# A change to a kernel

A Trainium2 kernel in Tile. Each change is traced through the code before it is run; then its result is given, and at the end why.

## The reference

~~~python
import numpy as np
import jax
import jax.numpy as jnp
def _softmax(x, axis=-1):
    return jax.nn.softmax(x, axis=axis)
def _gelu(x):
    return jax.nn.gelu(x, approximate=True)
def _silu(x):
    return jax.nn.silu(x)
def _sigmoid(x):
    return jax.nn.sigmoid(x)
def _layernorm(x, axis=-1, eps=1e-05):
    m = jnp.mean(x, axis=axis, keepdims=True)
    v = jnp.var(x, axis=axis, keepdims=True)
    return (x - m) / jnp.sqrt(v + eps)
def _scatter_add(tgt, idx, src, axis=0):
    return tgt.at[idx].add(src)
def _segment_sum(src, seg, n):
    return jax.ops.segment_sum(src, seg, n)
kernel_name = 'mk_gnn_resnorm_d1_gnn_r16_4ca5b6'
def setup_inputs(seed: int=0):
    np.random.seed(seed)
    _w = jnp.asarray
    def _rec_inputs():
        import jax
        import jax.numpy as jnp
        _gk = jax.random.key(seed)
        x = -0.0002221 + 1 * jax.random.normal(jax.random.fold_in(_gk, 1), (3125, 768), jnp.float32)
        _s = jax.random.randint(jax.random.fold_in(_gk, 2), (25000,), 0, 3125, jnp.int32)
        _d = jax.random.randint(jax.random.fold_in(_gk, 3), (25000,), 0, 3125, jnp.int32)
        _loop = jnp.arange(3125, dtype=jnp.int32)
        src = jnp.concatenate([_s, _d, _loop])
        dst = jnp.concatenate([_d, _s, _loop])
        _o = jnp.argsort(dst, stable=True)
        src = src[_o]
        dst = dst[_o]
        edge_type_3 = jax.random.randint(jax.random.fold_in(_gk, 12), (53125,), 0, 3, jnp.int32)
        return (x, src, dst, edge_type_3)
    x, src, dst, edge_type_3 = _rec_inputs()
    def _L0_gnn_setup():
        import jax, jax.numpy as jnp
        import numpy as np
        NEG_SLOPE = 0.2
        EPS = 1e-16
        N_NODES = 2048
        N_EDGES = 10000
        DIM = 768
        HEADS1 = 4
        OUT1 = DIM // HEADS1
        HEADS2 = 1
        OUT2 = DIM
        N_REL = 3
        def rgat_conv(x, W, q, k, b, src, dst, etype, heads, out_ch, n_nodes):
            xr = jnp.einsum('nd,rdf->rnf', x, W)
            oi = xr[etype, dst]
            oj = xr[etype, src]
            qi = oi @ q
            kj = oj @ k
            alpha = jax.nn.leaky_relu(qi + kj, NEG_SLOPE)
            m = jax.ops.segment_max(alpha, dst, num_segments=n_nodes)
            e = jnp.exp(alpha - m[dst])
            z = jax.ops.segment_sum(e, dst, num_segments=n_nodes)
            a = e / (z[dst] + EPS)
            msg = (a[:, :, None] * oj.reshape(-1, heads, out_ch)).reshape(-1, heads * out_ch)
            out = jax.ops.segment_sum(msg, dst, num_segments=n_nodes)
            return out + b
        key = jax.random.key(seed)
        ks = jax.random.split(key, 12)
        s = 0.02
        return {'x': jax.random.normal(ks[0], (N_NODES, DIM), dtype=jnp.float32), 'edge_index': jax.random.randint(ks[1], (2, N_EDGES), 0, N_NODES, dtype=jnp.int64), 'edge_type': jax.random.randint(ks[2], (N_EDGES,), 0, N_REL, dtype=jnp.int64), 'W1': jax.random.normal(ks[3], (N_REL, DIM, HEADS1 * OUT1), dtype=jnp.float32) * s, 'q1': jax.random.normal(ks[4], (HEADS1 * OUT1, HEADS1), dtype=jnp.float32) * s, 'k1': jax.random.normal(ks[5], (HEADS1 * OUT1, HEADS1), dtype=jnp.float32) * s, 'b1': jnp.zeros((HEADS1 * OUT1,), dtype=jnp.float32), 'W2': jax.random.normal(ks[6], (N_REL, DIM, HEADS2 * OUT2), dtype=jnp.float32) * s, 'q2': jax.random.normal(ks[7], (HEADS2 * OUT2, HEADS2), dtype=jnp.float32) * s, 'k2': jax.random.normal(ks[8], (HEADS2 * OUT2, HEADS2), dtype=jnp.float32) * s, 'b2': jnp.zeros((HEADS2 * OUT2,), dtype=jnp.float32)}
    _L0_gnn_all = _L0_gnn_setup()
    _L0_gnn_in = {k: v for k, v in _L0_gnn_all.items() if k in ('W1', 'q1', 'k1', 'b1', 'W2', 'q2', 'k2', 'b2')}
    del _L0_gnn_all
    return {'x': x, 'src': src, 'dst': dst, 'edge_type_3': edge_type_3, 'L0_gnn_W1': _L0_gnn_in['W1'], 'L0_gnn_q1': _L0_gnn_in['q1'], 'L0_gnn_k1': _L0_gnn_in['k1'], 'L0_gnn_b1': _L0_gnn_in['b1'], 'L0_gnn_W2': _L0_gnn_in['W2'], 'L0_gnn_q2': _L0_gnn_in['q2'], 'L0_gnn_k2': _L0_gnn_in['k2'], 'L0_gnn_b2': _L0_gnn_in['b2']}
def reference(x, src, dst, edge_type_3, L0_gnn_W1, L0_gnn_q1, L0_gnn_k1, L0_gnn_b1, L0_gnn_W2, L0_gnn_q2, L0_gnn_k2, L0_gnn_b2):
    import jax
    import jax.numpy as jnp
    def _L0_gnn_ref(x, edge_index, edge_type, W1, q1, k1, b1, W2, q2, k2, b2):
        import jax, jax.numpy as jnp
        import numpy as np
        NEG_SLOPE = 0.2
        EPS = 1e-16
        N_NODES = 2048
        N_EDGES = 10000
        DIM = 768
        HEADS1 = 4
        OUT1 = DIM // HEADS1
        HEADS2 = 1
        OUT2 = DIM
        N_REL = 3
        def rgat_conv(x, W, q, k, b, src, dst, etype, heads, out_ch, n_nodes):
            xr = jnp.einsum('nd,rdf->rnf', x, W)
            oi = xr[etype, dst]
            oj = xr[etype, src]
            qi = oi @ q
            kj = oj @ k
            alpha = jax.nn.leaky_relu(qi + kj, NEG_SLOPE)
            m = jax.ops.segment_max(alpha, dst, num_segments=n_nodes)
            e = jnp.exp(alpha - m[dst])
            z = jax.ops.segment_sum(e, dst, num_segments=n_nodes)
            a = e / (z[dst] + EPS)
            msg = (a[:, :, None] * oj.reshape(-1, heads, out_ch)).reshape(-1, heads * out_ch)
            out = jax.ops.segment_sum(msg, dst, num_segments=n_nodes)
            return out + b
        src, dst = (edge_index[0], edge_index[1])
        n = x.shape[0]
        h = rgat_conv(x, W1, q1, k1, b1, src, dst, edge_type, HEADS1, OUT1, n)
        h = jax.nn.elu(h)
        out = rgat_conv(h, W2, q2, k2, b2, src, dst, edge_type, HEADS2, OUT2, n)
        return out
    edge_index = jnp.stack([src, dst])
    x = _layernorm(x + _L0_gnn_ref(x, edge_index, edge_type_3, L0_gnn_W1, L0_gnn_q1, L0_gnn_k1, L0_gnn_b1, L0_gnn_W2, L0_gnn_q2, L0_gnn_k2, L0_gnn_b2), axis=-1)
    return x
_drawn_inputs = setup_inputs
def setup_inputs(seed=0):
    import zlib
    import numpy as np
    out = dict(_drawn_inputs(seed))
    spreads = {'L0_gnn_b1': (0.0, 0.1), 'L0_gnn_b2': (0.0, 0.1)}
    factors = {'L0_gnn_W1': 2.93, 'L0_gnn_q1': 8.0, 'L0_gnn_k1': 8.0, 'L0_gnn_q2': 8.0, 'L0_gnn_k2': 8.0}
    for name, (base, spread) in spreads.items():
        noise = np.random.default_rng([zlib.crc32(name.encode()), seed]).standard_normal(out[name].shape)
        drawn = base * np.exp(spread * noise) if base else spread * noise
        out[name] = jnp.asarray(drawn.astype(out[name].dtype))
    for name, factor in factors.items():
        out[name] = (out[name] * factor).astype(out[name].dtype)
    return out
~~~

## The kernel

This version passes the check below. Parts that the changes do not touch are left out, as marked.

~~~python
from contextlib import ExitStack
import concourse.bass as bass
import concourse.tile as tile
from concourse import mybir
from concourse._compat import with_exitstack
from concourse.masks import make_identity
F32 = mybir.dt.float32
F32R = mybir.dt.float32r
F16 = mybir.dt.float16
BF = mybir.dt.bfloat16
I32 = mybir.dt.int32
AF = mybir.ActivationFunctionType
# ... lines 13 to 17 left out
P = 128
# ... lines 19 to 26 left out
SL = 17
# ... lines 28 to 31 left out
SHIFT = 40
WINDOW = ((0, 3), (0,), (0,), (0,), (0, 1), (0, 1), (1,), (1,), (1, 2), (1, 2), (2,), (2,), (2, 3), (2, 3), (3,), (3,),
          (3,))
ROUNDS = ((0, 8), (4, 12), (2, 6, 10, 15), (5, 13), (1, 9, 14), (3, 7, 11, 16))
# ... lines 36 to 50 left out
):
# ... lines 52 to 55 left out
    NB = (N + P - 1) // P
# ... lines 57 to 62 left out
    EP = 125
# ... lines 64 to 68 left out
    LL = FRONT + E + BACK
    NK = (NB - 1) * SL + SLF
    V, S, G, T = nc.vector, nc.scalar, nc.gpsimd, nc.tensor
    OOB = float(1 << 20)
    dram = ctx.enter_context(tc.tile_pool(name="fdram", bufs=1, space=DRAM))
    keep = ctx.enter_context(tc.tile_pool(name="keep", bufs=1))
    first_rows = {0: 0, 1: 1, 2: 2}
    ed_d = dram.tile([4, LL], F32, name="ed_d")
# ... lines 77 to 86 left out
    G.iota(row, pattern=[[1, P]], base=0, channel_multiplier=0, allow_small_or_imprecise_dtypes=True)
    col = keep.tile([P, 1], F32, name="fcol")
    G.iota(col, pattern=[[0, 1]], base=0, channel_multiplier=1, allow_small_or_imprecise_dtypes=True)
# ... lines 90 to 100 left out
    after = keep.tile([P, 1], F32, name="after")
    V.tensor_single_scalar(after, col, float(SHIFT), op=ALU.is_equal)
# ... lines 103 to 122 left out
    class Buffers:
        def __init__(self):
            w = [("W", i) for i in range(R * DT)]
            self.waiting = w[:10] + [("x", 0)] + w[10:] + [("x", b) for b in range(1, NB)]
            self.spare = list(range(6)) + [7]
            self.at = {}
        def __getitem__(self, key):
            t = share[self.at[key]]
# ... lines 131 to 134 left out
        def free(self, *key):
            self.spare.append(self.at.pop(key))
            self.go()
        def go(self):
            while self.waiting and self.spare:
                key = self.waiting.pop(0)
                self.at[key] = self.spare.pop(0)
# ... lines 142 to 144 left out
                elif kind == "x":
                    n = min(P, N - i * P)
                    nc.sync.dma_start(self[key][:n], x[i * P:i * P + n, :])
    def prepare(work, bank, wide, half):
# ... lines 149 to 168 left out
        store(ed_d[1], dB)
        G.dma_start(ed_d[:, :FRONT], front)
        n = BACK // FRONT
        G.dma_start(ed_d[:, FRONT + E:].rearrange("r (c k) -> r c k", c=n),
# ... lines 173 to 180 left out
        store(ed_d[0], rx)
        yield
        win = wide[:EP, :ET + P]
        c = ed_d[1:2, FRONT:FRONT + 1]
# ... lines 185 to 188 left out
        store(ed_d[2], tf)
# ... lines 190 to 209 left out
        store(ed_d[3], df)
# ... lines 211 to 225 left out
    def split_parts(work, pts, w, name="t"):
        parts = []
        for i, pt in enumerate(pts):
            H, L = (work.tile([P, 2, w if name != "t" else 2 * P], F32R, name=f"{name}{s}{i}",
                              bufs=2 if name == "t" else 1) for s in "HL")
            S.copy(H[:, :, :w], pt[:, :, :w])
# ... lines 232 to 242 left out
    def weights_kq(buf, work, psum, bank, kqr, wk, kqs, wH, wL, nodes, more):
# ... lines 244 to 248 left out
        def turn(m):
            raw = [buf["W", 2 * m + c] for c in range(2)]
            pts = transposes(psum, raw)
            for c in range(2):
# ... lines 253 to 255 left out
                S.copy(hi, raw[c])
# ... lines 257 to 259 left out
        def product(m, parts):
# ... lines 261 to 264 left out
            S.copy(sm[:16], pk[:16, :2 * P])
# ... lines 266 to 292 left out
    def nodes_kq(buf, pre, work, psum, bank, wk, kqs, wH, wL, qq, more, edges_ready):
# ... lines 294 to 304 left out
        def product(m, parts):
# ... lines 306 to 309 left out
            S.copy(sm[:48, :w], pk[:48])
            return sm
        def place(m, sm):
# ... lines 313 to 319 left out
            S.copy(g[:, :nb], pb[:, :48 * nb].rearrange("p (c k) -> p c k", c=nb))
# ... lines 321 to 329 left out
        def first(i):
# ... lines 331 to 346 left out
            S.copy(o.rearrange("p (h f) -> p h f", h=H1)[:, 2 * c:2 * c + 2, :F1],
# ... lines 348 to 365 left out
        for m in range(1, NCH + 2):
            if m >= NCH:
                place(m - 2, prod.pop(m - 2))
            elif m > 1:
# ... lines 370 to 378 left out
    def base(b):
        return SLF + (b - 1) * SL if b else 0
# ... lines 381 to 384 left out
    def rounds(b):
        return [[j for j in r if j < slots(b)] for r in ROUNDS]
    regs = {}
# ... lines 388 to 400 left out
    def start(b, into):
        if b == 0:
            return 0
        if b not in into:
            into[b] = nc.sync.value_load(starts[0:1, 0, b:b + 1], min_val=0, max_val=E)
        return into[b]
# ... lines 407 to 410 left out
    def at(t, rw, off, ap, s):
        c = t[rw:rw + 1, bass.ds(s + (FRONT + off), 1)]
        return bass.AP(tensor=c.tensor, offset=c.offset, ap=ap)
# ... lines 414 to 417 left out
    def c_load(work, b):
        r0 = start(b, regs)
        n = slots(b)
        nx = work.tile([P, 1], F32, name="nx", bufs=1)
        nc.sync.dma_start(nx, at(ed_d, 1, n * P, [[0, P], [1, 1]], r0))
        dw = work.tile([SL, P], F32, name="dw", bufs=1)
        nc.sync.dma_start(dw[:n], at(ed_d, 1, 0, [[P, n], [1, P]], r0))
        c_st[b] = nx, dw
    def a_load(pre, b):
        s = a_st[b] = {}
        r0 = start(b, regs)
        s["T"] = edge_rows[b % 2]
        nc.sync.dma_start(s["T"][:3 * (SL + 1)], at(ed_d, 0, -SHIFT, [[LL, 3], [P, SL + 1], [1, P]], r0))
    def a_load2(work, b):
        s = a_st[b]
        r0 = start(b, regs)
        s["sT"] = work.tile([P, CAP], BF, name="sT", bufs=2)
        nc.sync.dma_start(s["sT"][:, SHIFT:], at(dr_d, 0, 0, [[0, P], [1, CAP - SHIFT]], r0))
        nc.sync.dma_start(s["sT"][:, :SHIFT], at(dr_d, 0, slots(b) * P - SHIFT, [[0, P], [1, SHIFT]], r0))
        s["q"] = work.tile([P, H1 * R * 3], BF, name="q1", bufs=2)
        nc.sync.dma_start(s["q"], nodes(b, q1_d))
# ... lines 439 to 449 left out
    def segments(at, end, every):
        while at < end:
            n = min(end, (at // every + 1) * every) - at
            yield (*divmod(at, every), n)
            at += n
    def phase1(pre, work, psum, wH, wL, qq):
# ... lines 456 to 465 left out
        def a_window(b):
            s = st[b]
            s["f"] = work.tile([H1 * (SL + 1), 3 * P + 1], F32, name="w", bufs=2)
            nc.sync.dma_start(s["f"], at(ed_d, 3, -P - 1 - SHIFT, [[P, SL + 1], [0, H1], [1, 3 * P + 1]],
                                             start(b, regs)))
# ... lines 471 to 477 left out
        def a_index2(b):
            pT = st[b]["pi"]
            c = SL + 1
            p3 = pT[:SHIFT, :3 * c].rearrange("p (r k) -> p r k", r=3)
# ... lines 482 to 552 left out
        def a_alpha(b):
# ... lines 554 to 559 left out
            V.tensor_copy(s["al"][:SHIFT, slots(b) + 1, :], s["al"][:SHIFT, 1, :])
# ... lines 561 to 567 left out
        def a_scan(b):
# ... lines 569 to 576 left out
            S.activation(s["e"], s["e"], AF.Exp)
# ... lines 578 to 580 left out
        def a_put(b):
            p = st.pop(b)["pa"][:, 3 * P:3 * P + HS].rearrange("p (j h) -> p j h", h=H1)
            V.tensor_copy(pall[:, b], p[:, :SL])
            V.tensor_copy(pall[:SHIFT, b, 0, :], p[:SHIFT, slots(b)])
# ... lines 585 to 587 left out
        spare = {NB - 2: dict(name="kq2", bufs=1), NB - 1: dict(name="w2hl", bufs=1)}
        def d_turn(b):
            xr = xs.pop(b)
            xt[b] = work.tile([P, 2, DT, P], F32R, **spare.get(b, dict(name="xT", bufs=2)))
# ... lines 592 to 596 left out
        def d_split(b):
            xr, p3 = st.pop(("x", b))
            xT = xt[b].rearrange("p s (c t) n -> p s c (t n)", c=2)
            S.copy(xT[:, 0], p3)
# ... lines 601 to 629 left out
        def d_row(b, f, n, po):
            got = 0
            for r, at, m in segments(f, f + n, D):
                if at == 0:
# ... lines 634 to 639 left out
                for h, at_, k in segments(at, at + m, F1):
                    if at_ == 0 and k == F1 and h % 2 == 0 and at + m >= (h + 2) * F1:
                        S.copy(o.rearrange("p (h f) -> p h f", h=H1)[:, h:h + 2, :F1],
                               po[:, got:got + 2 * F1].rearrange("p (h f) -> p h f", h=2))
                    elif not (at_ == 0 and k == F1 and h % 2 and at <= (h - 1) * F1):
                        S.copy(o[:, h * CW + at_:h * CW + at_ + k], po[:, got:got + k])
                    got += k
                if b >= GB and r == R - 1 or at + m == D:
                    c = 0
                    if b >= GB and r == R - 1:
                        c = at // F1 * CW + at % F1
                    e = RW if at + m == D else c + m // F1 * CW + m % F1
# ... lines 652 to 664 left out
        def w_split(i):
# ... lines 666 to 668 left out
            S.copy(hl[:, 0, :], w)
# ... lines 670 to 696 left out
        def even_gather(done, m):
            while asked and done * NE >= COLS * STEPS * (base(asked[0][0]) + asked[0][1] + 8 - AHEAD):
# ... lines 699 to 703 left out
        def a_loads(b):
            a_load(pre, b)
        def c_loads(b):
            c_load(work, b)
        def a_loads2(b):
            a_load2(work, b)
# ... lines 710 to 712 left out
        NE = base(NB - LATE)
# ... lines 714 to 720 left out
        turn = [base(b) * STEPS // NE for b in range(NB - LATE)]
# ... lines 722 to 724 left out
        for b in range(1, NB):
            more = {1: 3, 2: 2}.get(b, 0)
            for d, f in chain:
# ... lines 728 to 732 left out
                elif b < NB - LATE:
# ... lines 734 to 743 left out
        for b in reversed(range(NB)):
            for d, f in steps:
# ... lines 746 to 749 left out
                elif d == -9:
# ... lines 751 to 762 left out
        for n in range(max(ev) + 1):
# ... lines 764 to 788 left out
            elif b == 2 + R * DT and i == 0:
# ... lines 790 to 800 left out
    def phase2(work, psum, wH, wL):
# ... lines 802 to 811 left out
        blk = {}
# ... lines 813 to 822 left out
        def l_load(b):
            t = work.tile([P, D], F32, name="y", bufs=1)[:HS]
            late["f"], late["e"] = t[:, :3 * P + 1], t[:, 3 * P + 1:4 * P + 1]
            nc.sync.dma_start(late["f"], at(ed_d, 3, -P - 1 - SHIFT, [[P, SL + 1], [0, H1], [1, 3 * P + 1]],
                                             start(b, regs)))
        def l_alpha(b):
# ... lines 829 to 831 left out
            V.tensor_copy(al[:SHIFT, SL + 1, :], al[:SHIFT, 1, :])
# ... lines 833 to 837 left out
        def l_scan(b):
# ... lines 839 to 845 left out
            S.activation(e, e, AF.Exp)
        def l_back(b):
            T.transpose(late["pa"][:, 3 * P:3 * P + HS], late["e"], ident[:HS, :HS])
        def l_put(b):
            p = late["pa"][:, 3 * P:3 * P + HS].rearrange("p (j h) -> p j h", h=H1)
            V.tensor_copy(pall[:, b], p[:, :SL])
            V.tensor_copy(pall[:SHIFT, b, 0, :], p[:SHIFT, SL])
# ... lines 853 to 868 left out
        def sums(k):
            b, j = in_turn(k)
            n = [i for i, r in enumerate(rounds(b)) if r[-1] == j]
            batch = [x for x in (BATCHES if b else [[m] for m in range(len(ROUNDS))]) if n and n[0] == x[-1]]
# ... lines 873 to 900 left out
        def e_x(b):
            s = blk[b]
            s["ey"] = work.tile([P, D], F32, name="ey", bufs=1)
            S.activation(s["ey"], s["y"], AF.Exp)
# ... lines 905 to 908 left out
        def e_first(b):
# ... lines 910 to 919 left out
            for h in range(H1):
# ... lines 921 to 923 left out
                if h % 2:
                    f = slice(h // 2 * HALF, (h // 2 + 1) * HALF)
                    S.activation(ey[:, f], y[:, f], AF.Exp)
            busy(14)
            for c in range(2):
# ... lines 929 to 933 left out
                S.copy(hT[:, 0, c], pt[:, c, :3 * P])
# ... lines 935 to 947 left out
        def e_s(b):
# ... lines 949 to 951 left out
            S.copy(hT[:, 0], p3)
# ... lines 953 to 975 left out
        def d_row(b, p):
# ... lines 977 to 979 left out
            if p == 0:
                s["rows"] = nodes(b, tab2.rearrange("(n r) f -> n r f", r=R))
                s["q"] = work.tile([P, R], F32, name="q2", bufs=2)
                s["k"] = work.tile([P, R], F32, name="k2", bufs=2)
                V.tensor_copy(s["q"], po[:, :R])
                V.tensor_copy(s["k"], po[:, R:KQ])
            for r, at, m in segments(max(f, KQ) - KQ, f + n - KQ, D):
                o = rows[r]
                if at == 0 and r > 0:
                    V.tensor_copy(o[:, 0:1], s["k"][:, R - 1 - r:R - r])
                a = 1 if at == 0 and r == 0 else 0
                got = KQ + r * D + at - f
                S.copy(o[:, 1 + at - a:1 + at + m], po[:, got - a:got + m])
                last = b == NB - 1 and r == R - 1
                if last or at + m == D:
                    c = 1 + at if last and at else 0
                    e = RW if at + m == D else 1 + at + m
                    nc.sync.dma_start(s["rows"][:, r, c:e], o[:, c:e])
        def d_q(b):
            split3([q2s[:, b, :, i] for i in range(3)], blk[b]["q"], work, [P, R])
        ev = {}
        def when(k, f, *a):
            ev.setdefault(k, []).append((f, a))
        LAG = 5
        first = SLF + LAG - 1
        for i, b in enumerate(order):
            e = SLF + i * SL + LAG
            if i > 0:
                for d, f in ((1, e_y), (2, e_x), (3, e_h), (6, e_t), (8, e_s), (8, e_s2)):
                    when(e + d, f, b)
            e += 12
            for m in range(6 * R):
                k = e + m * SL // (6 * R) if i else first + 5 + m * (SL + 9) // (6 * R)
                when(k, d_part, b, m)
                for p, (f, n) in enumerate(PIECES):
                    if m < (f + n) * 6 * R / WW <= m + 1:
                        when(k + 1, d_row, b, p)
            when(e + 2 + SL, d_q, b)
        at_key = {base(2 + i // KEYS) + KEY_AT[i % KEYS]: [key_] for i, key_ in enumerate(keys)}
        for i in range(LATE):
            e = base(2 + (SL * (i + 1) - 1) // KEYS + 2) + LAG
            for d, f in ((8, l_load), (9, l_alpha), (9, l_max), (12, l_scan), (13, l_back), (16, l_put)):
                when(e + d, f, NB - LATE + i)
        for k in range(max(ev) + 1):
            if k < NK:
                gather(k)
            for i in at_key.get(k, ()):
                key(*i)
            if 0 <= k - LAG < NK:
                sums(k - LAG)
            if k == first:
                e_first(order[0])
            if 0 <= k - LAG + 2 < NK:
                high(k - LAG + 2)
            for f, a in ev.get(k, []):
                f(*a)
            if k == NK + LAG:
                for b in range(len(xbs)):
                    x_load3(b)
    def x_load3(b):
        nc.sync.dma_start(xbs[b % len(xbs)], nodes(b, xb_d))
    def phase3(work, psum):
        xbs.append(work.tile([P, D], F32, name="xb3", bufs=1))
        x_load3(len(xbs) - 1)
        NG = 44
        gs = work.tile([P, NG, RW], F32, name="G", bufs=1)
        als = [work.tile([P, SL + 3], F32, name=f"al2_{i}", bufs=1) for i in range(2)]
        for t in als:
            V.memset(t, 0.0)
        blk = {}
        st = {}
        whole_dep = mybir.DependencyInfo(mybir.DependencyClass.Sync, mybir.DependencyReason.DATA)
        stored = []
        landed = {}
        one = work.tile([1, P], BF, name="one", bufs=1)
        V.memset(one, 1.0)
        PLACES = [(j, w[0]) for j, w in enumerate(WINDOW)] + [(j, w[-1]) for j, w in enumerate(WINDOW) if len(w) > 1]
        assert [j for j, _ in PLACES[SL:]] == [0, 4, 5, 8, 9, 12, 13]
        dl_p = psum.tile([P, 512], F32, name="dl_p", bufs=1)[:, :NB * SL].rearrange("p (b j) -> p b j", j=SL)
        V.tensor_copy(dl_p, dl[:, :, :SL])
# ... lines 1060 to 1070 stand in the diff
        def a_spread(b, i):
            s = blk[b]
            if i == 0:
                s["sT"] = work.tile([P, CAP], BF, name="sT", bufs=1)
            n = min(4, SL - 4 * i) * P
            bc = psum.tile([P, 512], F32, name="bc", bufs=1)
            T.matmul(bc[:, :n], one, s["d"][:, 4 * i * P:4 * i * P + n], start=True, stop=True)
            s["bc", i] = bc, n
        def a_spread2(b, i):
            s = blk[b]
            bc, n = s["bc", i]
            V.tensor_scalar(s["sT"][:, 4 * i * P:4 * i * P + n], bc[:, :n], cols[:, b:b + 1], None, op0=ALU.is_equal)
        def a_q(b):
            s = blk[b]
            s["oh"] = work.tile([P, SL, R * 3], F32, name="oh", bufs=2)
            V.tensor_tensor(s["oh"], rel[:, b, :, None].to_broadcast([P, SL, R * 3]),
                            rel3.rearrange("p r s -> p (r s)")[:, None, :].to_broadcast([P, SL, R * 3]),
                            op=ALU.is_equal)
        def a_q2(b):
            s = blk[b]
            nq = R * 3
            pq = s["pq"] = psum.tile([P, 512], F32, name="pq", bufs=1)
            for j in range(SL):
                T.matmul(pq[:, j * nq:(j + 1) * nq], s["sT"][:, j * P:(j + 1) * P],
                         q2s[:, b].rearrange("p r s -> p (r s)"), start=True, stop=True)
        def a_q3(b):
            s = blk[b]
            oh = s["oh"]
            V.tensor_mul(oh, oh, s["pq"][:, :SL * R * 3].rearrange("p (j k) -> p j k", j=SL))
            s["qe"] = work.tile([P, SL], F32, name="qe", bufs=2)
            V.tensor_reduce(s["qe"], oh, AX.X, ALU.add)
        def a_alpha(b):
            s = blk[b]
            a = work.tile([P, SL], F32, name="a", bufs=2)
            i = 0
            while i < slots(b):
                c = (base(b) + i) % NG
                n = min(slots(b) - i, NG - c)
                V.tensor_add(a[:, i:i + n], s["qe"][:, i:i + n], gs[:, c:c + n, 0])
                i += n
            if i < SL:
                V.tensor_copy(a[:, i:], s["qe"][:, i:])
            al = als[b % 2]
            V.scalar_tensor_tensor(al[:, 1:SL + 1], a, NEG_SLOPE, a, op0=ALU.mult, op1=ALU.max)
            V.tensor_copy(al[:SHIFT, slots(b) + 1:slots(b) + 2], al[:SHIFT, 1:2])
        def a_turn(b):
            pa = blk[b]["pa"] = psum.tile([P, 512], F32, name="pa", bufs=1)
            for c in range(3):
                T.transpose(pa[:SL + 1, c * P:(c + 1) * P], als[b % 2][:, c:c + SL + 1], ident)
        def a_scan(b):
            s = blk[b]
            pa, f = s["pa"], s["f"]
            F = work.tile([SL + 1, 3 * P], F32, name="F", bufs=1)
            V.tensor_tensor_scan(F, f[:, 0:3 * P], pa[:SL + 1, :3 * P], -3e38, op0=ALU.add, op1=ALU.max)
            B = work.tile([SL + 1, 2 * P], F32, name="B", bufs=1)
            V.tensor_tensor_scan(B[:, ::-1], f[:, P + 1:3 * P + 1][:, ::-1], F[:, P:3 * P][:, ::-1], -3e38,
                                 op0=ALU.add, op1=ALU.max)
            s["e"] = work.tile([SL + 1, P], F32, name="e", bufs=2)
            V.tensor_sub(s["e"], pa[:SL + 1, P:2 * P], B[:, :P])
        def a_exp(b):
            e = blk[b]["e"]
            S.activation(e, e, AF.Exp)
        def a_back(b):
            s = blk[b]
            T.transpose(s["pa"][:, 3 * P:3 * P + SL + 1], s["e"], ident[:SL + 1, :SL + 1])
        def a_put(b):
            s = blk[b]
            s["p"] = work.tile([P, SL], F32, name="p2", bufs=3)
            V.tensor_copy(s["p"], s["pa"][:, 3 * P:3 * P + SL])
            k = 3 * P + slots(b)
            V.tensor_copy(s["p"][:SHIFT, 0:1], s["pa"][:SHIFT, k:k + 1])
        def marks(b):
            o = blk[b]["marks"] = work.tile([P, len(PLACES), 32], F32, name="marks", bufs=2)
            a = 0
            while a < len(PLACES):
                e, (j, t) = a, PLACES[a]
                while e < len(PLACES) and PLACES[e] == (j + e - a, t):
                    e += 1
                V.tensor_tensor(o[:, a:e, :], row[:, None, 32 * t:32 * t + 32].to_broadcast([P, e - a, 32]),
                                dl_p[:, b, j:j + e - a, None].to_broadcast([P, e - a, 32]), op=ALU.is_equal)
                a = e
        def weigh(b):
# ... lines 1153 to 1155 left out
            V.tensor_copy(pa[:SHIFT, 3 * P:3 * P + 1], pa[:SHIFT, k:k + 1])
# ... lines 1157 to 1163 left out
        def sums(b, n):
# ... lines 1165 to 1168 left out
            for c in range(2):
                for j, t in o:
# ... lines 1171 to 1173 left out
                    m = T.matmul(acc[32 * t:32 * t + 32, c, :HALF + c], blk[b]["marks"][:, PLACES.index((j, t)), :],
                             gs[:, (base(b) + j) % NG, 1 + c * HALF:][:, :HALF + c], start=(j == u[0]), stop=(j == u[-1]))
# ... lines 1176 to 1190 left out
            assert twos == [0, 4, 5, 8, 9, 12, 13]
            for o, q in ((one1, p[:, :, None].to_broadcast([P, SL, 32])),
                         (one2[:, 1:].rearrange("p (a c) f -> p a c f", c=2),
                          p[:, 4:16].rearrange("p (a c) -> p a c", c=4)[:, :, :2, None].to_broadcast([P, 3, 2, 32])),
                         (one2[:, 0], p[:, 0:1].to_broadcast([P, 32]))):
                V.tensor_tensor(o, o, q, op=ALU.mult)
        def busy(n):
            bc = psum.tile([P, 512], F32, name="bc", bufs=1)
            for _ in range(n):
                T.matmul(bc[:, :P], ident, ident, start=True, stop=True)
        def sums_last(c):
            b = NB - 1
            acc = psum.tile([P, 2, 512], F32, name="acc", bufs=2)
            blk[b]["acc", c] = acc
            f, n = ((0, FIRST), (FIRST, 512))[c]
            o = [(j, t) for r in rounds(b) for j in r for t in WINDOW[j]]
            for j, t in o:
                u = [x for x, y in o if y == t]
                T.matmul(acc[32 * t:32 * t + 32, 0, :n], place(j, t), gs[:, (base(b) + j) % NG, 1 + f:1 + f + n],
                         start=(j == u[0]), stop=(j == u[-1]))
        def e_last(c):
            s = blk[NB - 1]
            acc = s["acc", c][:, 0]
            f, n = ((0, FIRST), (FIRST, D - FIRST))[c]
            if c == 1:
                s["rz"] = work.tile([P, 1], F32, name="rz", bufs=2)
                V.tensor_scalar(s["rz"], acc[:, n:n + 1], EPS, None, op0=ALU.add)
                V.reciprocal(s["rz"], s["rz"])
                s["y"] = xbs[(NB - 1) % len(xbs)]
                s["stats"] = work.tile([P, 2, V.BN_STATS_DIM], F32, name="stats", bufs=2)
            y = s["y"][:, f:f + n]
            V.scalar_tensor_tensor(y, acc[:, :n], s["rz"], y, op0=ALU.mult, op1=ALU.add)
            V.bn_stats(s["stats"][:, c, :], y)
        def windows():
            lim = work.tile([P, 2, SL], F32, name="lim", bufs=1)
            for j in range(SL):
                V.memset(lim[:, 0, j:j + 1], 32.0 * WINDOW[j][0])
                V.memset(lim[:, 1, j:j + 1], 32.0 * WINDOW[j][-1] + 32.0)
            V.memset(lim[:, 1, 0:1], 32.0 * WINDOW[0][0] + 32.0)
            V.memset(lim[:SHIFT, 0, 0:1], 32.0 * WINDOW[0][-1])
            V.memset(lim[:SHIFT, 1, 0:1], 32.0 * WINDOW[0][-1] + 32.0)
            own = work.tile([P, NB], F32, name="own3", bufs=1)
            V.tensor_sub(own, n_all[:, 1:NB + 1], n_all[:, :NB])
            v = [work.tile([P, NB, SL], BF, name=f"v{i}", bufs=1) for i in range(2)]
            d = dl[:, :, :SL]
            V.tensor_tensor(v[0], d, lim[:, 0, None, :].to_broadcast([P, NB, SL]), op=ALU.is_ge)
            V.tensor_tensor(v[1], d, lim[:, 1, None, :].to_broadcast([P, NB, SL]), op=ALU.is_lt)
            V.tensor_mul(v[0], v[0], v[1])
            V.tensor_tensor(v[1], d, own[:, :, None].to_broadcast([P, NB, SL]), op=ALU.is_lt)
            V.tensor_tensor(v[1], v[1], v[0], op=ALU.is_gt)
            out_ = work.tile([P, 1], F32, name="outside", bufs=1)
            V.tensor_reduce(out_, v[1].rearrange("p b j -> p (b j)"), AX.X, ALU.add)
            return out_
        def windows2(out_):
            po = psum.tile([P, 512], F32, name="bc", bufs=1)
            T.matmul(po[:1, :1], out_, rel3[:, 1, 0:1], start=True, stop=True)
            V.tensor_add(bad[:, 0:1], bad[:, 0:1], po[:1, :1])
            V.tensor_add(flag, bad[:, 0:1], bad[:, 1:2])
        def e_y(b):
            s = blk[b]
            acc = s["acc"]
            rz = work.tile([P, 1], F32, name="rz", bufs=2)
            V.tensor_scalar(rz, acc[:, 1, HALF:HALF + 1], EPS, None, op0=ALU.add)
            V.reciprocal(rz, rz)
            y = s["y"] = xbs[b % len(xbs)]
            yc = y.rearrange("p (c f) -> p c f", c=2)
            V.scalar_tensor_tensor(yc, acc[:, :, :HALF], rz, yc, op0=ALU.mult, op1=ALU.add)
        def e_n(b):
            s = blk[b]
            y = s["y"]
            if b < NB - 1:
                stats = work.tile([P, 2, V.BN_STATS_DIM], F32, name="stats", bufs=2)
                for c in range(2):
                    V.bn_stats(stats[:, c, :], y[:, c * HALF:(c + 1) * HALF])
            else:
                stats = s["stats"]
            s["mv"] = work.tile([P, V.BN_AGGR_DIM], F32, name="mv", bufs=2)
            V.bn_aggr(s["mv"], stats)
            s["sd"] = work.tile([P, 1], F32, name="sd", bufs=2)
            V.tensor_scalar(s["sd"], s["mv"][:, 1:2], LN_EPS, None, op0=ALU.add)
        def e_sd(b):
            sd = blk[b]["sd"]
            S.activation(sd, sd, AF.Sqrt)
        spare = work.tile([1, 1], F32, name="spare", bufs=1)
        V.memset(spare, 1.0)
        def e_ready(f):
            S.activation(spare, spare, f)
        def e_low(b):
            s = blk[b]
            sd = s["sd"]
            V.reciprocal(sd, sd)
            s["low"] = work.tile([P, 1], F32, name="low", bufs=2)
            V.scalar_tensor_tensor(s["low"], s["mv"][:, 0:1], -1.0, sd, op0=ALU.mult, op1=ALU.mult)
        def e_out(b):
            s = blk[b]
            y = s["y"]
            if b < NB - 1:
                S.activation(y, y, AF.Identity, bias=s["low"], scale=s["sd"])
            else:
                S.activation(y[:, :HALF], y[:, :HALF], AF.Identity, bias=s["low"], scale=s["sd"])
                V.tensor_scalar(y[:, HALF:], y[:, HALF:], s["sd"], s["low"], op0=ALU.mult, op1=ALU.add)
            if b == NB - 1:
                i = G.indirect_dma_start(out=out, out_offset=_index(oidx), in_=y, in_offset=None, bounds_check=N - 1,
                                         oob_is_err=False)
            elif b == 0:
                i = nc.sync.dma_start(out[0:P, :], y)
            else:
                n = nc.sync.value_load(starts[0:1, 2, b:b + 1], min_val=0, max_val=N - P)
                i = nc.sync.dma_start(out[bass.ds(n, P), :], y)
            if b > 0:
                tc.add_manual_dep(i.ins, stored[-1].name, whole_dep, reason="the next group's rows go over this one's")
            stored.append(i.ins)
        ev = {}
        def when(k, f, *a):
# ... lines 1305 to 1312 stand in the diff
            for d, f in ((10, a_q), (11, a_q2), (12, a_q3)):
                when(q + d, f, b)
            e = base(b) + slots(b)
            for d, f in ((2, a_alpha), (3, a_turn), (4, a_scan), (5, a_exp), (6, a_back), (7, a_put)):
                if f is not a_put or b == NB - 1:
                    when(e + d, f, b)
            s = base(b) + LAG + max(slots(b) - SL, -1)
            if b < NB - 1:
# ... lines 1321 to 1331 stand in the diff
                s = NK + 8
                when(s, weigh_last)
                for f in (sums_last, e_last):
                    for c in (1, 0):
                        when(s + 1, f, c)
                s += 4
            for d, f in ((0, e_y), (1, e_n), (4, e_sd), (5, e_low), (7, e_out)):
                if f is e_y and b == NB - 1:
# ... lines 1340 to 1345 stand in the diff
        when(NK + 6, e_ready, AF.Sqrt)
        for k in range(max(ev) + 1):
            if k < NK:
                gather(k)
            for f, a in ev.get(k, []):
                f(*a)
            if k == 0:
                outside = windows()
            if k == 1:
                windows2(outside)
    with tc.manual_schedule():
        with tc.tile_pool(name="share", bufs=1) as pool:
            share = [pool.tile([P, RW], F32, name=f"share{i}") for i in range(9)]
            two = pall.rearrange("p b j h -> p (b j h)")
            xbs = [t[:, :D] for t in share] + [two[:, i * D:(i + 1) * D] for i in range(2)]
            with tc.tile_pool(name="wbuf", bufs=1) as wbuf:
                wH = wbuf.tile([P, DT, WW], F32R, name="wH")
                wL = wbuf.tile([P, DT, WW], F32R, name="wL")
                with tc.tile_pool(name="pre", bufs=1) as pre:
                    qq = pre.tile([P, NB, H1, R], F32, name="qq")
                    with tc.tile_pool(name="work0", bufs=1) as work, tc.tile_pool(
                        name="psum0", bufs=1, space=PSUM
                    ) as psum:
                        bank = psum.tile([P, 512], F32, name="bank")
                        bits = prepare(work, bank, share[8], share[6].bitcast(BF))
                        def more(n):
                            for _ in range(n):
                                next(bits, None)
                        buf = Buffers()
                        buf.go()
                        kqr = work.tile([P, DT, 2, H1], F32, name="kqr", bufs=1)
                        for s, name in ((0, "k"), (1, "q")):
                            nc.scalar.dma_start(kqr[:, :, s, :], l1[name].rearrange("(t p) h -> p t h", p=P))
                        wk, kqs = (work.tile([P, DT, P], F32R, name=n) for n in ("wk", "kqs"))
                        for _ in range(2):
                            edge_rows.append(pre.tile([64, P], F32, name=f"T{len(edge_rows)}"))
                            V.memset(edge_rows[-1], 0.0)
                        def edges_ready():
                            more(100)
                            a_load(pre, 0)
                        turns = nodes_kq(buf, pre, work, psum, bank, wk, kqs, wH, wL, qq, more, edges_ready)
                        weights_kq(buf, work, psum, bank, kqr, wk, kqs, wH, wL, next(turns), more)
                        next(turns)
                    with tc.tile_pool(name="work1", bufs=1) as work, tc.tile_pool(
                        name="psum1", bufs=1, space=PSUM
                    ) as psum:
                        phase1(pre, work, psum, wH, wL, qq)
                with tc.tile_pool(name="work2", bufs=1) as work, tc.tile_pool(name="psum2", bufs=1, space=PSUM) as psum:
                    phase2(work, psum, wH, wL)
            with tc.tile_pool(name="work3", bufs=1) as work, tc.tile_pool(name="psum3", bufs=1, space=PSUM) as psum:
                phase3(work, psum)
    return nc.values_load(flag, min_val=0, max_val=1 << 24)
@with_exitstack
def kernel_body(
    ctx: ExitStack,
    tc: tile.TileContext,
    x: bass.AP,
    src: bass.AP,
    dst: bass.AP,
    etype: bass.AP,
    layers,
    out: bass.AP,
):
    nc = tc.nc
    N, D = x.shape
    R = layers[0]["W"].shape[0]
    E = src.shape[0]
    NB = (N + P - 1) // P
    NP = NB * P
    DT = D // P
    HALF = D // 2
    EP = 125
    ET = E // EP
    assert EP * ET == E and D % P == 0
    NS = (E + NB * P) // P + 1
    NSP = (NS + GRP - 1) // GRP * GRP
    GG, GJ = 17, 25
    assert GG * GJ == ET
    dram = ctx.enter_context(tc.tile_pool(name="dram", bufs=1, space=DRAM))
    const = ctx.enter_context(tc.tile_pool(name="const", bufs=1))
# ... lines 1426 to 1431 left out
    nc.gpsimd.iota(row, pattern=[[1, P]], base=0, channel_multiplier=0,
                   allow_small_or_imprecise_dtypes=True)
    col = const.tile([P, 1], F32, name="col")
    nc.gpsimd.iota(col, pattern=[[0, 1]], base=0, channel_multiplier=1,
# ... lines 1436 to 1477 left out
    def dense(ly, block, w, rows, tab, qtab, work, psum, before=None):
# ... lines 1479 to 1530 left out
        blk = prep.tile([EP, ET], I32, name="blk")
        nc.vector.tensor_single_scalar(blk, dsti, 7, op=ALU.logical_shift_right)
# ... lines 1533 to 1555 left out
    def place_edges(prep, psum, erec, oh, s, cnt, below, ones):
# ... lines 1557 to 1568 left out
        base = prep.tile([EP, NB], F32, name="base")
        nc.vector.tensor_scalar(base, start[:EP, :NB], float(P), -1.0, op0=ALU.mult, op1=ALU.add)
        nc.vector.tensor_add(base, base, pc[:EP, 1, :NB])
        nc.vector.tensor_add(s, s, base[:, :, None].to_broadcast([EP, NB, ET]))
# ... lines 1573 to 1591 left out
        nc.gpsimd.iota(ks, pattern=[[1, NS]], base=0, channel_multiplier=0,
# ... lines 1593 to 1600 left out
        for b in range(NB):
            at, end = start[:, b:b + 1], start[:, b + 1:b + 2]
            nc.vector.scalar_tensor_tensor(sb, ks, at, sb, op0=ALU.is_ge, op1=ALU.add)
            nc.vector.scalar_tensor_tensor(first, ks, at, first, op0=ALU.is_equal, op1=ALU.add)
# ... lines 1605 to 1607 left out
        nc.vector.scalar_tensor_tensor(last, sb, float(P), last, op0=ALU.mult, op1=ALU.add)
# ... lines 1609 to 1626 left out
    def edges(ly, tab, qtab, agg, work, psum):
# ... lines 1628 to 1667 left out
        def maxima(k):
# ... lines 1669 to 1677 left out
            nc.scalar.activation(sc, fall, AF.Exp)
# ... lines 1679 to 1685 left out
        def weights(k):
# ... lines 1687 to 1690 left out
            nc.scalar.activation(p, ex, AF.Exp)
# ... lines 1692 to 1695 left out
        def sums(k):
# ... lines 1697 to 1733 left out
        stages = [(load, 0), (scores, 3), (by_node, 4), (maxima, 5), (by_edge, 6), (weights, 7), (sums, 8),
# ... lines 1735 to 1766 left out
    with tc.tile_pool(name="prep", bufs=1) as prep, tc.tile_pool(name="dwork", bufs=2) as work, tc.tile_pool(
# ... lines 1768 to 1787 left out
    with tc.tile_pool(name="dwork2", bufs=2) as work, tc.tile_pool(name="dpsum2", bufs=2, space=PSUM) as psum:
        bias1 = spread_bias(l1, work)
        def h_block(b):
# ... lines 1791 to 1796 left out
            nc.scalar.activation(low[:n], low[:n], AF.Exp)
# ... lines 1798 to 1832 left out
def kernel(**inputs):
# ... lines 1834 to 1845 left out
    layers = [
        {**{n: args[f"L0_gnn_{n}{i}"] for n in ("W", "q", "k", "b")}, "H": int(inputs[f"L0_gnn_q{i}"].shape[1]),
         "name": f"sums{i}"}
# ... lines 1849 to 1860 left out
~~~

## The check

Each version is built for the chip and then run in the instruction-level simulator with its race detector on. The run must end, and the outputs must be finite and agree with the reference within bounds. A version can fail by a data race, a semaphore race, a deadlock, NaN or inf, wrong values, a read of memory that it has not written, or a refusal by the build. The simulator fills memory that was never written with NaN and refuses most reads of bytes that still belong to an earlier tile. Tile gives a tile its slot at its first write; tiles of one tag take their slots in the order in which the code first writes them, while other ready work may be reordered; a deadlock over slots is found when the kernel is built.

## Change 1, to the kernel above

~~~diff
--- before.py
+++ after.py
@@ -1060,11 +1060,14 @@
         def gather(k):
             b, j = slot(k)
             landed[b, j] = gather_rows(gs[:, k % NG, :], tab2, b, j).ins.name
+        def a_load2(b):
+            s = blk[b]
+            r0 = start(b, regs)
+            s["f"] = work.tile([SL + 1, 3 * P + 1], F32, name="f", bufs=2)
+            nc.sync.dma_start(s["f"], at(ed_d, 3, -P - 1 - SHIFT, [[P, SL + 1], [1, 3 * P + 1]], r0))
         def a_load(b):
             s = blk[b] = {}
             r0 = start(b, regs)
-            s["f"] = work.tile([SL + 1, 3 * P + 1], F32, name="f", bufs=2)
-            nc.sync.dma_start(s["f"], at(ed_d, 3, -P - 1 - SHIFT, [[P, SL + 1], [1, 3 * P + 1]], r0))
             s["d"] = work.tile([1, CAP], BF, name="d", bufs=2)
             nc.sync.dma_start(s["d"][:, SHIFT:], at(dr_d, 0, 0, [[CAP, 1], [1, CAP - SHIFT]], r0))
             nc.sync.dma_start(s["d"][:, :SHIFT], at(dr_d, 0, slots(b) * P - SHIFT, [[CAP, 1], [1, SHIFT]], r0))
@@ -1305,8 +1308,9 @@
             ev.setdefault(k, []).append((f, a))
         LAG = SL + 10
         for b in range(NB):
-            when(max(base(b) - 12, 0), a_load, b)
-            q = base(b) - 4 if b > 1 else 2 + 12 * b
+            when(max(base(b) - 17, 0), a_load, b)
+            when(max(base(b) - 12, 0), a_load2, b)
+            q = max(base(b) - 10, 27) if b > 1 else 2 + 12 * b
             for i in range(5):
                 when(q + 2 * i, a_spread, b, i)
                 when(q + 1 + 2 * i, a_spread2, b, i)
@@ -1321,11 +1325,13 @@
                 when(base(b) + (9 if b else 2), marks, b)
                 when(e + 7, weigh, b)
             for n in range(len(ROUNDS)):
-                if b < NB - 1:
+                if b < NB - 2:
+                    when(e + (9 + 2 * n if n < 4 else 17 + n), sums, b, n)
+                elif b < NB - 1:
                     when(e + 9 + n // 2, sums, b, n)
                 else:
                     when(base(b) + 2 * n, high_last, n)
-            s += len(ROUNDS)
+            s += len(ROUNDS) + (7 if b < NB - 2 else 0)
             if b + len(xbs) < NB:
                 when(s + 30, x_load3, b + len(xbs))
             if b == NB - 1:
@@ -1340,6 +1346,8 @@
                     continue
                 late = {e_n: NK + 1, e_sd: NK + 1, e_low: NK + 9, e_out: NK + 9}
                 when(late[f] if b == NB - 2 and f in late else s + d, f, b)
+            if b < NB - 2:
+                when(s + 7, e_ready, AF.Exp)
         for k, n in ((NK + 1, 8), (NK + 3, 8), (NK + 6, 4)):
             when(k, busy, n)
         when(NK + 1, e_ready, AF.Exp)
~~~

### Trace

1. The diff, in order.
 - Hunk 1a: a new `a_load2(b)` takes over the allocation of `s["f"]` (tag "f", bufs=2, [18, 385] F32) and its DMA from `ed_d` row 3.
 - Hunk 1b: `a_load(b)` keeps `blk[b] = {}` and the two DMAs into `s["d"]` (tag "d", bufs=2, [1, CAP] BF).
 - Hunk 2: `a_load` moves to `max(base(b) - 17, 0)`, `a_load2` sits at `max(base(b) - 12, 0)`, and `q` for b > 1 becomes `max(base(b) - 10, 27)`. Tags touched: d, f, sT, bc, oh, pq, qe.
 - Hunk 3: for b < NB - 2, `sums(b, n)` goes to e+9, 11, 13, 15, 21, 22, and `s` grows by 7. Touches acc, marks, gs, xbs and the output stores.
 - Hunk 4: for b < NB - 2, `when(s + 7, e_ready, AF.Exp)`, an in-place activation on the [1,1] tile `spare`.

2. Numbers. N = 3125 gives NB = 25; E = 53125. `SLF` and `slots` are in left-out lines; ROUNDS names j up to 16, so SLF = 17 is used as a working value. Then base(0)=0, base(1)=17, base(2)=34, base(12)=204, base(22)=374, base(23)=391, base(24)=408, NK=425. The event loop emits `gather(k)` first, then the functions listed at k.

3. Does `a_load2` find `blk[b]`? For b=0 both fall at k=0, and the list appends `a_load` first. For b=1 they are at 0 and 5, b=2 at 17 and 22, b=24 at 391 and 396. `blk[b] = {}` always precedes. The register comes from `start(b, regs)`, which loads only when absent.

4. Tag "f": f(2) at k=22 takes the slot of f(0). The reader is `a_scan(0)` at e+4 = 21. In the middle, f(12) is at 192 and `a_scan(10)` at 187+4 = 191. One trip apart, on the right side; the times of f have not changed.

5. Tag "d": d(2) at 17 replaces d(0), read by `a_spread(0, i)` at 2..10. d(3) at 34 replaces d(1), read at 14..22. d(12) at 187 replaces d(10), whose spreads run at base(10)-10 = 160 to 168. Writes stay in block order, and b=2's load at 17 precedes its first spread at 27.

6. Tag "sT", bufs=1: q(1)=14, so `a_q2(1)` reads at 25; `a_spread(2,0)` runs at 27 and `a_spread2(2,0)` first writes at 28. q(3)=41 against `a_q2(2)` at 38. In steady state `a_q2(b-1)` is at base(b)-16 and the next first write at base(b)-9. The old sT is finished with before the new one begins.

7. "bc" and "pq", both bufs=1: each `a_spread` at q+2i is read by `a_spread2` at q+2i+1 before the next. Block 1 ends at 23, block 2 spans 27..36, block 3 starts at 41. `windows2` allocates bc at k=1, before block 0's spread at 2. pq is written at q+11 and read at q+12. "oh" is made at q+10 and used at q+12, with two buffers.

8. "qe", bufs=2: now produced at base(b)+2 and read by `a_alpha(b)` at base(b+1)+2. qe(b+2) comes at base(b+2)+2, later by 17 trips. For the start: qe(2) at 39 replaces qe(0), read at 19; qe(3) at 53 replaces qe(1), read at 36. That closes.

9. Could the delayed sums lose their gathered rows? `gather(k)` writes ring slot k % 44. The row j=0 of block b is overwritten at base(b)+44 = e+27, and is read in round 0 at e+9. Round 5 holds j = 3, 7, 11, 16 and runs at e+22; j=3 is overwritten at e+30. Round 4 has j=1 at e+21, overwritten at e+28. No row is overwritten before its matmul is issued, and Tile tracks the later write against it.

10. "marks", bufs=2: marks(b) is last read at e+22; marks(b+2) is made at base(b+2)+9 = e+26. "acc", bufs=2: begun at e+9, read by `e_y(b)` at s = base(b)+27+6+7 = base(b)+40 = e+23, after round 5. acc(b+1) begins at e+26, acc(b+2) at e+43. No slot is asked for before its earlier tile's last use. The body of `sums` is partly left out; its printed start and stop flags depend on round order, which is kept.

11. Store order and x loads: `e_out(b)` is at base(b)+47; b=22 gives 421, b=23 stays at NK+9 = 434, and b=24 follows, so `stored[-1]` remains the previous block. `x_load3(b + 12)` at s+30 follows `e_out(b)` at s+7 and precedes `e_y(b+12)` by over 100 trips.

12. The new `e_ready` calls. The definition is `S.activation(spare, spare, f)`, with `V.memset(spare, 1.0)` once. Its output is its own input. In the earlier code it got one Exp at NK+1 and one Sqrt at NK+6: 1, 2.718, 1.649. Does any line reset `spare` between calls now? `e_sd` takes the square root of `sd`, not of `spare`; `spare` in phase 1 is another local name. No printed line of phase 3 writes it again.

13. Running it: b=0 at k=47: exp(1) = 2.718. b=1 at 64: exp(2.718) = 15.15. b=2 at 81: exp(15.15) = about 3.8e6. b=3 at 98: exp(3.8e6), far above fp32's range (the exponent limit is near 88.7), giving +Inf. The later calls, b=4 to 22, the Exp at NK+1 and the Sqrt at NK+6 keep Inf. The Trainium skill's ScalarE page has `out = func(scale * in + bias)`, with NaN and infinities as special inputs; nothing there clamps Exp to a finite value.

14. Does Inf reach `out`? `spare` is read only by `e_ready`, so the output rows remain finite and right. The non-finite value exists on the way, in an SBUF write by ScalarE. The dependence through `spare` makes it certain on every schedule, since each call reads the previous call's result.

15. Weighing: the moves of loads, spreads and sums close with margins of one to seventeen trips. The table-warming activation feeds itself 23 extra Exp calls and overflows at the fourth. The forecast is a failure by an infinity on the way; the remaining chance of passing lies in a check that looks only at outputs.

Verdict before the run: it produces NaN or inf (chance of passing: 10 in 100).

### Result

The version produced NaN or inf.

~~~text
NonfiniteError: dt.float32@spare_17991_set:[[1, 1], [1, 1]]_acted has 1 nonfinite elements, 100%
~~~

## Trying a fix

Steps 12 and 13 found it: `spare_17991`, a [1, 1] float32 tile, is the `spare` that `e_ready` feeds back to itself, and its one element is the nonfinite 100%. A repair can give every call a constant finite input; the bf16 tile `one` already holds 1.0.

~~~diff
--- before.py
+++ after.py
@@ -1278,5 +1278,5 @@
         V.memset(spare, 1.0)
         def e_ready(f):
-            S.activation(spare, spare, f)
+            S.activation(spare, one[:, 0:1], f)
         def e_low(b):
             s = blk[b]
~~~

Every call now computes Exp(1) = 2.718 or Sqrt(1) = 1 from `one`, which no printed line rewrites after its memset, so nothing can grow however many calls there are. No tile is added, and the bf16 input is legal for ScalarE. The added Exp calls and the moved loads and sums stay. The remaining risk is a fault in the new timing, resting on left-out lines, that the infinity hid; the trace's margins make that unlikely. Chance of passing: 88 in 100.

The patched version passed the check.

The run confirms that the patched version passes in the simulator; it was not run on a chip. Reading `one[:, 0:1]` cures the fault and gives up no part of change 1. It leaves `V.memset(spare, 1.0)` without a reader. Moving that memset into `e_ready` would also mend the input, at the price of a VectorE write that each activation would have to wait for.

## Why change 1 failed

The deciding rule is plain arithmetic together with the checker's refusal of a non-finite result: a function applied to its own output is judged over the number of calls, not over one.

The in-place line also stands in the passing kernel. There the count protected it: one Exp, then one Sqrt.

On a chip (not run), the output rows would not be harmed, because only `e_ready` reads `spare`. The Trainium skill's ScalarE page gives +Inf to +Inf for Exp, so only the checker objects.

The trace in hindsight. The forecast was right. Steps 12 to 14 decided it: they quote the in-place activation, find no reset and place the overflow at the fourth call, b=3.

Step 15 is wrong in "margins of one to seventeen trips": by its own step 5, d(12) is at 187 against a last read at 168, which is nineteen.

SLF = 17 and the bodies of `sums` and `slots` rested on left-out lines. The overflow depends on none of them, only on the number of Exp calls.

The result settles the doubt whether the check looks at intermediates. The patched version keeps the moved loads, spreads and sums and passes, so those closings are borne out in the simulator.

To carry over. When a change adds calls of an instruction, such as a table-warming activation, check whether its tile is both input and output, and iterate the function over the number of calls without a reset.
